# A change to a kernel

A Trainium2 kernel in Tile for eight cores. Each change is traced through the code before it is run; then its result is given, and at the end why.

## The inputs

From the reference program:

~~~python
kernel_name = 'mk_sandwich_d1_jaxref_r8_a5c188'
~~~

The reference program's inputs, by name, type and shape, before any split over the cores:

~~~text
L0_attn_query: bfloat16 [32, 256, 128]
L0_attn_Wq: bfloat16 [128, 128]
L0_attn_Wk: bfloat16 [128, 128]
L0_attn_Wv: bfloat16 [128, 128]
L0_attn_Wo: bfloat16 [128, 128]
L0_attn_bo: bfloat16 [128]
L0_ffn_router_w: bfloat16 [128, 8]
L0_ffn_router_b: bfloat16 [8]
L0_ffn_w1: bfloat16 [8, 128, 512]
L0_ffn_b1: bfloat16 [8, 512]
L0_ffn_w2: bfloat16 [8, 512, 128]
L0_ffn_b2: bfloat16 [8, 128]
L0_ffn_ow1: bfloat16 [128, 512]
L0_ffn_ob1: bfloat16 [512]
L0_ffn_ow2: bfloat16 [512, 128]
L0_ffn_ob2: bfloat16 [128]
~~~

## The kernel

This version passes the check below. Parts that the changes do not touch are left out, as marked.

~~~python
import numpy as np
import concourse.bass as bass
import concourse.tile as tile
from concourse import mybir
from concourse.replica_groups import PhysicalAddress, get_dma_mask_from_physical, logical_to_physical_core_id
F32 = mybir.dt.float32
I32 = mybir.dt.int32
F16 = mybir.dt.float16
BF16 = mybir.dt.bfloat16
ACT = mybir.ActivationFunctionType
OP = mybir.AluOpType
AX = mybir.AxisListType
D = 128
E = 8
CAP = 160
HID = 512
NS = 10
SHIFT = 8.0
DLO = 2.0 ** -17.5
DHI = 1e8
EPS = 1e-5
def input_shard_spec():
    return {}
def _tables():
    p = np.arange(128)
    m = p % 64
    half = p // 64
    d8 = p % 8
    inv = (1.0 / 10000.0 ** (np.arange(0, 8, 2, dtype=np.float32) / 8)).astype(np.float32)
    ang = np.arange(256, dtype=np.float32)[None, :] * inv[d8 % 4][:, None]
    cos = np.cos(ang)
    sin = np.sin(ang) * np.where(d8 < 4, -1.0, 1.0)[:, None]
    rope = np.concatenate([cos, sin], 1).astype(np.float16)
    mm = np.arange(64)[None, :]
    pp = p[:, None]
    f0 = (pp > mm)
    pk = np.where(pp < 64, mm >= pp, pp > 64 + mm)
    dd = mm >= (pp % 64)
    mask = np.concatenate([np.tile(f0, (1, 4)), np.tile(pk, (1, 4)), np.tile(dd, (1, 8))], 1).astype(np.float16)
    ident = np.eye(128, dtype=np.float16)
    utri = ((half[:, None] == half[None, :]) & (p[:, None] < p[None, :])).astype(np.float16)
    sel = np.zeros((128, 2, 128), np.float16)
    for pr in range(2):
        for h in range(2):
            sel[h * 64:(h + 1) * 64, pr, 2 * pr + h] = 1
    jm = np.zeros((128, 4), np.float32)
    for j in range(4):
        jm[:, j] = ((p // 8) % 4 == j)
    lb = 2 * np.arange(2)[:, None] + half[None, :]
    base = np.tile((8 * lb).reshape(1, 256), (128, 1)).astype(np.float16)
    gkey = np.full((8, 128), 1000, np.float32)
    for c in range(8):
        for r in range(8):
            gkey[c, r * 16:r * 16 + 4] = 8 * np.arange(4) + r - c
    selloc = np.zeros((128, 256), np.float16)
    selloc[0:4] = np.arange(4)[:, None] < lb.reshape(1, 256)
    iota = np.tile(np.arange(NS * 128, dtype=np.float16)[None], (128, 1))
    slotid = np.zeros((128, NS), np.float32)
    for s in range(NS):
        slotid[:, s] = s * 160 + p if s < E else (4 * (s - E) + p // 32) * 160 + 128 + p % 32
    eL = np.tile(np.arange(E).astype(np.float32)[None], (128, 1))
    erev = np.tile((E - np.arange(E)).astype(np.float32)[None], (128, 1))
    tq = 64 * np.arange(4)[None, :] + m[:, None]
    rmax = 1.0 / (DLO * np.minimum(tq + 1, 128))
    f32 = np.concatenate([jm, slotid, eL, erev, rmax], 1).astype(np.float32)
    f16 = np.concatenate([rope, ident, mask], 1)
    f16b = np.concatenate([utri, sel.reshape(128, 256), base, selloc, iota], 1)
    kk = np.arange(256)[None, None, :]
    amask = np.where((kk <= tq[:, :, None]) & (kk > tq[:, :, None] - 128), 0.0, -1e30).astype(np.float32).reshape(128, 1024)
    return f32, f16, f16b, gkey, amask
def kernel(tc, ins, outs):
    nc = tc.nc
# ... lines 73 to 81 left out
    with ExitStack() as es:
        cp = es.enter_context(tc.tile_pool(name="const", bufs=1))
        wk = es.enter_context(tc.tile_pool(name="work", bufs=2))
        epst = cp.tile([128, 1], F32, name="epst")
        nc.vector.memset(epst[:], EPS)
        nshift = cp.tile([128, 1], F32, name="nshift")
        nc.vector.memset(nshift[:], -SHIFT)
        warm = cp.tile([128, 1], F32, name="warm")
        pid = nc.sync.partition_id()
        x = [cp.tile([128, 4, D], BF16, name=f"x{pr}") for pr in range(2)]
        qv = query.rearrange("(l c) (k m) d -> l c m k d", c=8, m=64)
        for pr in range(2):
            for bp in range(2):
                nc.sync.dma_start(out=x[pr][bp * 64:(bp + 1) * 64], in_=qv[2 * pr + bp, bass.ds(pid, 1)][0])
        xr = [cp.tile([128, 4, D], BF16, name=f"xr{pr}") for pr in range(2)]
        wsb = cp.tile([128, 4, D], BF16, name="wsb")
        for i, n in enumerate(["Wq", "Wk", "Wv", "Wo"]):
            nc.scalar.dma_start(out=wsb[:, i, :], in_=ins["L0_attn_" + n][:, :])
        c16 = cp.tile([128, 512 + 128 + 1024], F16, name="c16")
# ... lines 101 to 103 left out
        c32 = cp.tile([128, 4 + NS + 20], F32, name="c32")
        nc.scalar.dma_start(out=c32[:], in_=t_f32[:, :])
        nc.scalar.dma_start(out=c16[:, 640:1664], in_=t_f16[:, 640:1664])
        bz = cp.tile([128, 128 + 8 + 128], BF16, name="bz")
        nc.gpsimd.memset(bz[:], 0.0)
        nc.sync.dma_start(out=bz[0:1, 0:128], in_=ins["L0_attn_bo"][:].unsqueeze(0))
        nc.sync.dma_start(out=bz[0:1, 128:136], in_=ins["L0_ffn_router_b"][:].unsqueeze(0))
        nc.sync.dma_start(out=bz[0:1, 136:264], in_=ins["L0_ffn_ob2"][:].unsqueeze(0))
        be = cp.tile([128, HID + 128], BF16, name="be")
        nc.gpsimd.memset(be[:], 0.0)
        nc.sync.dma_start(out=be[0:E, 0:HID], in_=ins["L0_ffn_b1"][:, :])
        nc.sync.dma_start(out=be[0:E, HID:HID + 128], in_=ins["L0_ffn_b2"][:, :])
        rw = cp.tile([128, E], BF16, name="rw")
        nc.sync.dma_start(out=rw[:], in_=ins["L0_ffn_router_w"][:, :])
        c16b = cp.tile([128, 128 + 768 + NS * 128], F16, name="c16b")
        nc.sync.dma_start(out=c16b[:], in_=t_f16b[:, :])
        gkey = cp.tile([128, 1], F32, name="gkey")
        nc.sync.dma_start(out=gkey[:], in_=t_gkey[bass.ds(pid, 1), :].rearrange("o p -> p o"))
        b1n = cp.tile([4, 128], BF16, name="b1n")
        nc.sync.dma_start(out=b1n[:], in_=ins["L0_ffn_ob1"][:].rearrange("(c p) -> c p", p=128))
        ow1 = cp.tile([128, HID], BF16, name="ow1")
        nc.sync.dma_start(out=ow1[:], in_=ins["L0_ffn_ow1"][:, :])
        ow2 = cp.tile([128, 4, D], BF16, name="ow2")
        nc.sync.dma_start(out=ow2[:], in_=ins["L0_ffn_ow2"][:].rearrange("(c p) d -> p c d", p=128))
        qr_ = query.rearrange("(l c) (m k) d -> l c m k d", c=8, k=4)
        for pr in range(2):
            for bp in range(2):
                nc.sync.dma_start(out=xr[pr][bp * 64:(bp + 1) * 64], in_=qr_[2 * pr + bp, bass.ds(pid, 1)][0])
        w1 = cp.tile([128, E, HID], BF16, name="w1")
        nc.sync.dma_start(out=w1[:], in_=ins["L0_ffn_w1"][:].rearrange("e d h -> d e h"))
        w2 = cp.tile([128, E, 4, D], BF16, name="w2")
        nc.sync.dma_start(out=w2[:], in_=ins["L0_ffn_w2"][:].rearrange("e (c p) d -> p e c d", p=128))
        cosT = c16[:, 0:256]
        sinT = c16[:, 256:512]
        ident = c16[:, 512:640]
        mask = c16[:, 640:1664]
        utri = c16b[:, 0:128]
        sel = c16b[:, 128:384].rearrange("p (i c) -> p i c", i=2)
        base = c16b[:, 384:640]
        selloc = c16b[:, 640:896]
        iota = c16b[:, 896:896 + NS * 128]
        jm = c32[:, 0:4]
        slotid = c32[:, 4:4 + NS]
        eL = c32[:, 4 + NS:12 + NS]
        erev = c32[:, 12 + NS:20 + NS]
        rmax = c32[:, 20 + NS:24 + NS]
        ones = cp.tile([128, 128], F16, name="ones")
        nc.gpsimd.memset(ones[:], 1.0)
        PIECES = ((0, 2), (2, 2), (4, 2), (6, 2))
        allo = [cp.tile([128, 8, n, D], BF16, name=f"allo{i}") for i, (_, n) in enumerate(PIECES)]
        identb = cp.tile([128, 128], BF16, name="identb")
        nc.vector.tensor_copy(identb[:], ident)
        V0 = [cp.tile([128, 16, 9], F16, name=f"V0_{b}") for b in range(4)]
        V1 = [cp.tile([128, 16, 9], F16, name=f"V1_{b}") for b in range(4)]
        Vp = [cp.tile([128, 16, 2, 9], F16, name=f"Vp_{b}") for b in range(4)]
        Vd = [cp.tile([128, 8, 2, 9], F16, name=f"Vd_{b}") for b in range(4)]
        kTs = [cp.tile([128, 4, 2, 4, 64], F16, name=f"kT{pr}") for pr in range(2)]
        nc.vector.memset(kTs[0][:], 0.0)
        nc.gpsimd.memset(kTs[1][:], 0.0)
        for b in range(4):
            nc.gpsimd.memset(V0[b][:, :, 8:9], 1.0)
            nc.gpsimd.memset(V1[b][:, :, 8:9], 1.0)
            for t in (Vp[b], Vd[b]):
                nc.gpsimd.memset(t[:], 0.0)
                nc.gpsimd.memset(t[0:64, :, 0, 8:9], 1.0)
                nc.gpsimd.memset(t[64:128, :, 1, 8:9], 1.0)
        x2 = cp.tile([128, 8, D], F32, name="x2")
        xn2T = cp.tile([128, 8, 128], F16, name="xn2T")
        magic = cp.tile([128, 1], F32, name="magic")
        nc.gpsimd.memset(magic[:], float(0x5F3759DF))
        def ln_stats(src, n, tag, act=False):
            v = nc.vector
            st = wk.tile([128, n, 6], F32, name="st" + tag)
            mv = wk.tile([128, n, 2], F32, name="mv" + tag)
            for i in range(n):
                v.bn_stats(st[:, i, :], src[:, i, :])
            for i in range(n):
                v.bn_aggr(mv[:, i, :], st[:, i, :])
            if act:
                r = wk.tile([128, n], F32, name="lr" + tag)
                nc.scalar.activation(r[:], mv[:, :, 1], ACT.Sqrt, bias=epst[:])
                y = wk.tile([128, n], F32, name="ly" + tag)
                v.reciprocal(y[:], r[:])
                return mv, y
            t = wk.tile([128, n], F32, name="lt" + tag)
            v.tensor_scalar(t[:], mv[:, :, 1], EPS, None, OP.add)
            y = wk.tile([128, n], F32, name="ly" + tag)
            v.tensor_scalar(y[:].bitcast(I32), t[:].bitcast(I32), -0.5, magic[:], OP.mult, OP.add)
            a = wk.tile([128, n], F32, name="la" + tag)
            for _ in range(2):
                v.tensor_tensor(a[:], y[:], y[:], OP.mult)
                v.scalar_tensor_tensor(a[:], a[:], -0.5, t[:], OP.mult, OP.mult)
                v.scalar_tensor_tensor(y[:], a[:], 1.5, y[:], OP.add, OP.mult)
            return mv, y
        def ln_shift(st, n, tag):
            nm = wk.tile([128, n], F32, name="nm" + tag)
            nc.vector.scalar_tensor_tensor(nm[:], st[0][:, :, 0], -1.0, st[1][:], OP.mult, OP.mult)
            return nm
        def ln_apply_act(dst, src, st, nm, i):
            nc.scalar.activation(dst, src, ACT.Identity, bias=nm[:, i:i + 1], scale=st[1][:, i:i + 1])
        def ln_apply(dst, src, st, i):
            mv, y = st
            nc.vector.tensor_scalar(dst, src, mv[:, i, 0:1], y[:, i:i + 1], OP.subtract, OP.mult)
        psS = es.enter_context(tc.tile_pool(name="psS", bufs=3, space=bass.MemoryType.PSUM))
        psO = es.enter_context(tc.tile_pool(name="psO", bufs=1, space=bass.MemoryType.PSUM))
        psM = es.enter_context(tc.tile_pool(name="psM", bufs=3, space=bass.MemoryType.PSUM))
        pp = es.enter_context(tc.tile_pool(name="pp", bufs=3))
        mp = es.enter_context(tc.tile_pool(name="mp", bufs=1))
        def bank(name, dt=F32):
            return psM.tile([128, 4, 128], dt, name=name, tag="m")
        wT = cp.tile([128, 6, D], F16, name="wT")
        bo16 = cp.tile([128, D], F16, name="bo16")
        nc.gpsimd.memset(bo16[:], 0.0)
        def weights():
            pw = bank("pw", BF16)
            for i in range(3):
                nc.tensor.transpose(pw[:, i, :], wsb[:, i, :], identb[:])
            for i, dst in ((1, 2), (0, 0)):
                nc.scalar.copy(wT[:, dst, :], pw[:, i, :])
                src = pw[:, i, :].rearrange("p (h t r) -> p h t r", h=16, t=2)
                rot = wT[:, dst + 1, :].rearrange("p (h t r) -> p h t r", h=16, t=2)
                nc.scalar.copy(rot[:, :, 0, :], src[:, :, 1, :])
                nc.scalar.copy(rot[:, :, 1, :], src[:, :, 0, :])
            nc.scalar.copy(wT[:, 4, :], pw[:, 2, :])
        def out_weights():
            pw = bank("pw", BF16)
            nc.tensor.transpose(pw[:, 3, :], wsb[:, 3, :], identb[:])
            ws = wk.tile([128, 1], F32, name="ws")
            nc.vector.tensor_reduce(ws[:], pw[:, 3, :], AX.X, OP.add)
            nc.vector.tensor_scalar(ws[:], ws[:], -1.0 / D, None, OP.mult)
            nc.scalar.activation(wT[:, 5, :], pw[:, 3, :], ACT.Identity, bias=ws[:])
            bs = wk.tile([1, 1], F32, name="bs")
            nc.vector.tensor_reduce(bs[:], bz[0:1, 0:128], AX.X, OP.add)
            nc.vector.tensor_scalar(bs[:], bs[:], -1.0 / D, None, OP.mult)
            nc.vector.tensor_scalar(bo16[0:1, :], bz[0:1, 0:128], bs[:], None, OP.add)
        qm = [cp.tile([128, 4, 2, 4, 64], F16, name=f"qm{pr}") for pr in range(2)]
        kT = kTs
        tab = c16[:, 0:512].rearrange("p (r q m) -> p r q m", r=2, q=4)
        xns = [cp.tile([128, 4, D], F16, name=f"xn{pr}") for pr in range(2)]
        def first_norm(pr):
            lnA = ln_stats(x[pr], 4, "A", pr == 0)
            for i in range(4):
                ln_apply(xns[pr][:, i, :], x[pr][:, i, :], lnA, i)
        def prep(pr):
# ... lines 248 to 251 left out
            xnT = wk.tile([128, 2, 4, 64], F16, name="xnT")
# ... lines 253 to 258 left out
            for bp in range(2):
                for which in (2, 0):
                    pq = psM.tile([128, 2, 4, 64], F32, name="pq", tag="m")
                    for r in range(2):
                        nc.tensor.matmul(pq[:, r], wT[:, which + r, :], xnT[:, bp], start=True, stop=True)
                    t = wk.tile([128, 2, 4, 64], F16, name="t")
# ... lines 265 to 270 left out
                    else:
                        qr = wk.tile([128, 4, 64], F16, name="qr")
# ... lines 273 to 279 left out
                values(pr, bp, xnT)
        def values(pr, bp, xnT):
            b = 2 * pr + bp
            pv0 = bank("pv0")
# ... lines 284 to 298 left out
        sc = float(1.0 / np.sqrt(8.0))
        def expo(dst, src):
            nc.scalar.activation(dst[:].rearrange("p a b -> p (a b)"), src[:], ACT.Exp, bias=nshift[:], scale=sc)
        def attend(pr, o2, bps):
# ... lines 303 to 305 left out
            for bp in bps:
                b = 2 * pr + bp
                rows = slice(bp * 64, bp * 64 + 64)
                SD = psS.tile([128, 512], F32, name="SD", tag="s")
# ... lines 310 to 313 left out
                PD = pp.tile([128, 8, 64], F16, name="PD")
# ... lines 315 to 318 left out
                for g in range(4):
                    SA = psS.tile([128, 512], F32, name="SA", tag="s")
                    SB = psS.tile([128, 512], F32, name="SB", tag="s")
# ... lines 322 to 331 left out
                    PA = pp.tile([128, 8, 64], F16, name="PA")
                    PB = pp.tile([128, 8, 64], F16, name="PB")
# ... lines 334 to 349 left out
        def obanks():
            return [psO.tile([128, 2, 16, 9], F32, name=n, tag=n) for n in ("oA", "oB")]
        rdt = [cp.tile([128, 4, 16], F32, name=f"rd{pr}") for pr in range(2)]
        okt = cp.tile([128, 2, 64], F16, name="okt")
        at = [cp.tile([128, 4, 16, 8], F16, name=f"at{pr}") for pr in range(2)]
        def normal(pr, o2):
            for hf, o in ((0, o2[0]), (1, o2[1])):
                rd = rdt[pr][:, 2 * hf:2 * hf + 2]
                nc.vector.reciprocal(rd, o[:, :, :, 8])
                nc.vector.tensor_tensor(at[pr][:, 2 * hf:2 * hf + 2], o[:, :, :, 0:8],
                                        rd.unsqueeze(3).to_broadcast([128, 2, 16, 8]), OP.mult)
        def suits(pr):
            c1 = wk.tile([128, 4, 16], F32, name="c1")
            nc.vector.tensor_tensor(c1[:], rdt[pr][:], rmax.unsqueeze(2).to_broadcast([128, 4, 16]), OP.is_le)
            nc.vector.scalar_tensor_tensor(okt[:, pr], rdt[pr][:].rearrange("p a b -> p (a b)"), 1.0 / DHI,
                                           c1[:].rearrange("p a b -> p (a b)"), OP.is_ge, OP.mult)
        def with_max(pr):
            am = sp.tile([128, 4, 256], F32, name="am")
            nc.sync.dma_start(out=am[:].rearrange("p a b -> p (a b)"), in_=t_amask[:, :])
            with tc.For_i(0, 16) as h:
                qh = sp.tile([128, 8, 64], F16, name="qh")
                kh = sp.tile([128, 8, 64], F16, name="kh")
                nc.vector.tensor_copy(kh[:], kT[pr][:].rearrange("p g b a m -> p g (b a) m")[:, bass.ds(h // 4, 1)][:, 0])
                nc.vector.tensor_copy(qh[:], qm[pr][:].rearrange("p j b a m -> p j (b a) m")[:, bass.ds(h % 4, 1)][:, 0])
                vh = sp.tile([128, 2, 2, 9], F16, name="vh")
# ... lines 375 to 377 left out
                S = sp.tile([128, 4, 256], F32, name="S")
                for q2 in range(2):
                    ps = psS.tile([128, 2, 256], F32, name="ps", tag="s")
# ... lines 381 to 385 left out
                mxs = sp.tile([128, 4], F32, name="mxs")
                nc.vector.tensor_reduce(mxs[:], S[:], AX.X, OP.max)
                nc.vector.tensor_tensor(S[:], S[:], mxs[:].unsqueeze(2).to_broadcast([128, 4, 256]), OP.subtract)
                P = sp.tile([128, 4, 256], F16, name="P")
                nc.scalar.activation(P[:].rearrange("p a b -> p (a b)"), S[:].rearrange("p a b -> p (a b)"), ACT.Exp, scale=sc)
                pt8 = psS.tile([128, 8, 128], F16, name="pt8", tag="s")
# ... lines 392 to 394 left out
                PT = sp.tile([128, 8, 128], F16, name="PT")
                nc.vector.tensor_copy(PT[:], pt8[:])
                po9 = psS.tile([128, 4, 9], F32, name="po9", tag="s")
# ... lines 398 to 403 left out
                rs = sp.tile([128, 4], F32, name="rs")
                nc.vector.reciprocal(rs[:], po9[:, :, 8])
                ah = sp.tile([128, 4, 8], F16, name="ah")
                nc.vector.tensor_tensor(ah[:], po9[:, :, 0:8], rs[:].unsqueeze(2).to_broadcast([128, 4, 8]), OP.mult)
                nc.vector.tensor_copy(at[pr][:, :, bass.ds(h, 1), :][:, :, 0, :], ah[:])
        xn2t = [cp.tile([128, 4, D], F16, name=f"xn2_{pr}") for pr in range(2)]
        def post(pr):
            pa = bank("pa", F16)
            aT = wk.tile([128, 4, 128], F16, name="aT")
# ... lines 413 to 425 left out
            return po
        def first_stats(pr, po):
            lnB = ln_stats(po, 4, "B", pr == 1)
            return lnB
        def add_back(pr, po, lnB):
            xs = x2[:, pr * 4:pr * 4 + 4, :]
            if pr == 0:
                for i in range(4):
                    nc.scalar.activation(xs[:, i, :], po[:, i, :], ACT.Copy, scale=lnB[1][:, i:i + 1])
                for hf in (slice(0, 2), slice(2, 4)):
                    nc.gpsimd.tensor_tensor(xs[:, hf], xs[:, hf], xr[pr][:, hf], OP.add)
                return
            for i in range(4):
                nc.vector.scalar_tensor_tensor(xs[:, i, :], po[:, i, :], lnB[1][:, i:i + 1], xr[pr][:, i, :], OP.mult, OP.add)
        def second_stats(pr):
            lnC = ln_stats(x2[:, pr * 4:pr * 4 + 4, :], 4, "C", True)
            return lnC, ln_shift(lnC, 4, "C") if pr == 0 else None
        def second_norm(pr, st):
            lnC, nmC = st
            xs, xn2 = x2[:, pr * 4:pr * 4 + 4, :], xn2t[pr]
            for i in ((0, 2, 1, 3), (0, 1, 2, 3))[pr]:
                if pr == 0 and i >= 2:
                    nc.gpsimd.tensor_scalar(xn2[:, i, :], xs[:, i, :], lnC[0][:, i, 0:1], lnC[1][:, i:i + 1], OP.subtract, OP.mult)
                elif pr == 0:
                    ln_apply_act(xn2[:, i, :], xs[:, i, :], lnC, nmC, i)
                else:
                    ln_apply(xn2[:, i, :], xs[:, i, :], lnC, i)
        def second_turn(pr):
            for hf, ii in ((0, (0, 1)), (1, (2, 3))):
                pt = psM.tile([128, 2, 128], F16, name="pt", tag="m")
                for k, i in enumerate(ii):
                    nc.tensor.transpose(pt[:, k, :], xn2t[pr][:, i, :], ident)
                (nc.vector.tensor_copy if hf and pr else nc.scalar.copy)(xn2T[:, pr * 4 + 2 * hf:pr * 4 + 2 * hf + 2, :], pt[:])
        ho = mp.tile([128, 4, 1024], F16, name="ho")
        yov = mp.tile([128, 8, D], F16, name="yov")
        b1T = mp.tile([128, 4], F32, name="b1T")
        def overflow(pr):
            xf = xn2T[:, pr * 4:pr * 4 + 4, :].rearrange("p a b -> p (a b)")
            for c in range(4):
                ph = (psS, psM)[pr].tile([128, 512], F32, name="ph", tag="sm"[pr])
                nc.tensor.matmul(ph[:], ow1[:, c * 128:(c + 1) * 128], xf, start=True, stop=True)
                nc.scalar.activation(ho[:, c, pr * 512:(pr + 1) * 512], ph[:], ACT.Relu, bias=b1T[:, c:c + 1])
        def overflow2(pr):
            pv = psO.tile([128, 4, D], F32, name="pov", tag=("oA", "oB")[pr])
            for i in range(4):
                for c in range(4):
                    nc.tensor.matmul(pv[:, i, :], ho[:, c, pr * 512 + i * 128:pr * 512 + (i + 1) * 128], ow2[:, c, :], start=(c == 0), stop=False)
                nc.tensor.matmul(pv[:, i, :], ones[:], bz[:, 136:264], start=False, stop=True)
            nc.scalar.copy(yov[:, pr * 4:pr * 4 + 4, :], pv[:])
        first_norm(0)
        weights()
# ... lines 477 to 497 left out
        okm = cp.tile([128, 1], F16, name="okm")
        nc.vector.tensor_reduce(okm[:], okt[:].rearrange("p a b -> p (a b)"), AX.X, OP.min)
        pk1 = bank("pk1")
        nc.tensor.matmul(pk1[0:1, 0, 0:1], okm[:], ones[:, 0:1], start=True, stop=True)
        flag = cp.tile([1, 1], I32, name="flag")
        nc.vector.tensor_scalar(flag[:], pk1[0:1, 0, 0:1], 127.5, None, OP.is_lt)
        unsafe = nc.values_load(flag[0:1, 0:1], min_val=0, max_val=1,
                                skip_runtime_bounds_check_because="the comparison above writes 0 or 1")
        add_back(1, po1, first_stats(1, po1))
        add_back(0, po0, ln0)
# ... lines 508 to 513 left out
        with tc.If(unsafe != 0, preferred_fallthrough_block=False):
            with tc.tile_pool(name="sp", bufs=1) as sp:
# ... lines 516 to 521 left out
        if True:
            pl = psM.tile([128, 8, 8], F32, name="pl", tag="m")
            for i in range(8):
                nc.tensor.matmul(pl[:, i, :], xn2T[:, i, :], rw[:], start=True, stop=False)
                nc.tensor.matmul(pl[:, i, :], ones[:], bz[:, 128:136], start=False, stop=True)
            mx = mp.tile([128, 8], F32, name="mx")
            nc.vector.tensor_reduce(mx[:], pl[:], AX.X, OP.max)
            oh = mp.tile([128, 8, 8], F32, name="oh")
            nc.vector.tensor_tensor(oh[:], pl[:], mx[:].unsqueeze(2).to_broadcast([128, 8, 8]), OP.is_equal)
            nc.vector.tensor_tensor(oh[:], oh[:], erev.unsqueeze(1).to_broadcast([128, 8, 8]), OP.mult)
            nc.vector.tensor_reduce(mx[:], oh[:], AX.X, OP.max)
            nc.vector.tensor_tensor(oh[:], erev.unsqueeze(1).to_broadcast([128, 8, 8]),
                                    mx[:].unsqueeze(2).to_broadcast([128, 8, 8]), OP.is_equal)
            ohb = mp.tile([128, 8, 8], F16, name="ohb")
            nc.vector.tensor_copy(ohb[:], oh[:])
            pc = psM.tile([128, 8], F32, name="pc", tag="m")
            for i in range(8):
                nc.tensor.matmul(pc[:], sel[:, i // 4, :], ohb[:, i, :], start=(i == 0), stop=(i == 7))
            cnt = mp.tile([128, 8], F16, name="cnt")
            nc.vector.tensor_copy(cnt[:], pc[:])
            gc = mp.tile([128, 8], F16, name="gc")
            with tc.collective(replica_groups=[list(range(8))], shared_outs=[gc[:]], sems=1) as cc:
                (recv,) = cc.sems
                inc = cc.remote_dma_broadcast_einops(gc[:], cnt[0:16, :], remote_sem=recv, repeat="R p f -> S (R p) f")
                cc.wait_inc(recv, inc, acquire=[gc[:]])
            esel = cp.tile([128, E, 160], F16, name="esel")
            nc.gpsimd.tensor_copy(esel[:, 0, 0:1], gc[:, 0:1])
            nc.gpsimd.tensor_copy(esel[:], ident[:, 0:E].unsqueeze(2).to_broadcast([128, E, 160]))
            esr = cp.tile([128, 2, 4, 32], F16, name="esr")
            nc.gpsimd.tensor_copy(esr[:, 0, 0, 0:1], gc[:, 0:1])
            nc.gpsimd.tensor_copy(esr[:].rearrange("p a b c -> p (a b) c"), ident[:, 0:E].unsqueeze(2).to_broadcast([128, E, 32]))
            for t in allo:
                nc.gpsimd.tensor_copy(t[:, 0, 0, 0:1], gc[:, 0:1])
                nc.gpsimd.memset(t[:], 0.0)
            cum = mp.tile([128, 2, 4, 8], F32, name="cum")
            oh4 = oh[:].rearrange("p (a k) e -> p a k e", a=2)
            nc.vector.tensor_copy(cum[:, :, 0, :], oh4[:, :, 0, :])
            for k in range(1, 4):
                nc.vector.tensor_tensor(cum[:, :, k, :], cum[:, :, k - 1, :], oh4[:, :, k, :], OP.add)
            def ranks(dst, before, cn):
                pk = psM.tile([128, 2, 8], F32, name="pk", tag="m")
                for pr in range(2):
                    for k in range(4):
                        nc.tensor.matmul(pk[:, pr, :], utri, ohb[:, pr * 4 + k, :], start=(k == 0), stop=False)
                    nc.tensor.matmul(pk[:, pr, :], before[:, pr * 128:(pr + 1) * 128], cn[:], start=False, stop=True)
                tmp = wk.tile([128, 2, 4, 8], F32, name="tmp")
                for pr in range(2):
                    nc.vector.tensor_tensor(tmp[:, pr], cum[:, pr], pk[:, pr, :].unsqueeze(1).to_broadcast([128, 4, 8]), OP.add)
                nc.vector.tensor_tensor(tmp[:], tmp[:], oh4, OP.mult)
                nc.vector.tensor_reduce(dst[:], tmp[:].rearrange("p a k e -> p (a k) e"), AX.X, OP.add)
            loc = mp.tile([128, 8], F32, name="loc")
            ranks(loc, selloc, cnt)
            overflow(0)
            overflow(1)
            overflow2(0)
            overflow2(1)
            eof = mp.tile([128, 8], F32, name="eof")
            tmp2 = mp.tile([128, 8, 8], F32, name="tmp2")
            nc.vector.tensor_tensor(tmp2[:], oh[:], eL.unsqueeze(1).to_broadcast([128, 8, 8]), OP.mult)
            nc.vector.tensor_reduce(eof[:], tmp2[:], AX.X, OP.add)
            slot = mp.tile([128, 8], F32, name="slot")
            far = mp.tile([128, 8], F32, name="far")
            nc.vector.tensor_scalar(eof[:], eof[:], 160.0, -1.0, OP.mult, OP.add)
            nc.vector.tensor_scalar(far[:], loc[:], 160.5, 2047.0, OP.is_gt, OP.mult)
            nc.vector.tensor_tensor(slot[:], eof[:], loc[:], OP.add)
            nc.vector.tensor_tensor(slot[:], slot[:], far[:], OP.max)
            xe = mp.tile([128, NS * 128], F16, name="xe")
            pgs = [psS.tile([128, 512], F32, name=f"pg{c}", tag="s") for c in range(3)]
            for i in range(8):
                t = mp.tile([128, NS * 128], F16, name=f"ohs{i}")
                nc.vector.tensor_scalar(t[:], iota, slot[:, i:i + 1], None, OP.is_equal)
                for c in range(3):
                    cn = (512, 512, 256)[c]
                    nc.tensor.matmul(pgs[c][:, 0:cn], xn2t[i // 4][:, i % 4, :], t[:, c * 512:c * 512 + cn], start=(i == 0), stop=(i == 7))
            nc.scalar.copy(xe[:, 0:512], pgs[0][:])
            nc.vector.tensor_copy(xe[:, 512:1024], pgs[1][:])
            nc.scalar.copy(xe[:, 1024:1280], pgs[2][:, 0:256])
            gsel = mp.tile([128, 256], F16, name="gsel")
            nc.vector.tensor_scalar(gsel[:], base, gkey[:], None, OP.is_gt)
            rk = mp.tile([128, 8], F32, name="rk")
            ranks(rk, gsel, gc)
            nval = mp.tile([128, 8], F32, name="nval")
            nc.vector.tensor_scalar(nval[:], rk[:], float(CAP) + 0.5, None, OP.is_gt)
            yon = mp.tile([128, 8, D], F16, name="yon")
            for i in range(8):
                nc.gpsimd.tensor_scalar(yon[:, i, :], yov[:, i, :], nval[:, i:i + 1], None, OP.mult)
            slotv = mp.tile([128, 8], F32, name="slotv")
            nc.vector.scalar_tensor_tensor(slotv[:], nval[:], 2047.0, slot[:], OP.mult, OP.max)
            srow = mp.tile([128, 8, 128], F16, name="srow")
            for hf in range(2):
                pd = psM.tile([128, 512], F32, name="pd", tag="m")
                for i in range(4):
                    dg = wk.tile([128, 128], F16, name="dg")
                    nc.vector.tensor_scalar(dg[:], ident, slotv[:, hf * 4 + i:hf * 4 + i + 1], None, OP.mult)
                    nc.tensor.matmul(pd[:, i * 128:(i + 1) * 128], ones[:], dg[:], start=True, stop=True)
                nc.scalar.copy(srow[:, hf * 4:hf * 4 + 4, :].rearrange("p a b -> p (a b)"), pd[:])
            he = mp.tile([128, 32, 160], F16, name="he")
            hev = he[:].rearrange("p (e c) k -> p c e k", c=4)
            for c in range(4):
                for gi, (e0, n) in enumerate(((0, 3), (3, 3), (6, 2))):
                    ph = psS.tile([128, 512], F32, name="phe", tag="s")
                    pv3 = ph[:, 0:480].rearrange("p (u k) -> p u k", u=3)
                    nc.tensor.matmul(ph[:, 0:n * 160], be[:, c * 128:(c + 1) * 128], esel[:, e0:e0 + n, :].rearrange("p a b -> p (a b)"),
                                     start=True, stop=False, skip_group_check=True)
                    for e in range(e0, e0 + n):
                        nc.tensor.matmul(pv3[:, e - e0, :], w1[:, e, c * 128:(c + 1) * 128], xe[:, e * 160:(e + 1) * 160], start=False, stop=True,
                                         skip_group_check=True)
                    if gi != 1:
                        nc.scalar.activation(hev[:, c, e0:e0 + n, :], pv3[:, 0:n], ACT.Relu)
                    else:
                        nc.vector.tensor_scalar(hev[:, c, e0:e0 + n, :], pv3[:, 0:n], 0.0, None, OP.max)
            ohT = mp.tile([128, NS, 1024], F16, name="ohT")
            for t in range(NS):
                nc.vector.tensor_scalar(ohT[:, t, :], srow[:].rearrange("p a b -> p (a b)"), slotid[:, t:t + 1], None, OP.is_equal)
            y = mp.tile([128, NS, D], F16, name="y")
            for s0 in range(0, NS, 4):
                n = min(4, NS - s0)
                py = psM.tile([128, 4, D], F32, name="py", tag="m")
                for s in range(s0, s0 + n):
                    o = py[:, s - s0, :]
                    if s < E:
                        nc.tensor.matmul(o, esel[:, s, 0:128], be[:, HID:HID + 128], start=True, stop=False)
                        for c in range(4):
                            nc.tensor.matmul(o, he[:, 4 * s + c, 0:128], w2[:, s, c, :], start=False, stop=(c == 3))
                    else:
                        nc.tensor.matmul(o, esr[:, s - E].rearrange("p a b -> p (a b)"), be[:, HID:HID + 128], start=True, stop=False, skip_group_check=True)
                        for c in range(4):
                            for q in range(4):
                                e = 4 * (s - E) + q
                                nc.tensor.matmul(py[32 * q:32 * q + 32, s - s0, :], he[:, 4 * e + c, 128:160], w2[:, e, c, :], start=False, stop=(c == 3),
                                                 tile_position=(0, 32 * q), skip_group_check=True)
                nc.scalar.copy(y[:, s0:s0 + n, :], py[:, 0:n, :])
            fin = []
            for pi, (i0, n) in enumerate(PIECES):
                f = (psM if pi % 2 else psS).tile([128, n, D], F32, name=f"f{pi}", tag="ms"[1 - pi % 2])
                for k in range(n):
                    i = i0 + k
                    for t in range(NS):
                        nc.tensor.matmul(f[:, k, :], ohT[:, t, i * 128:(i + 1) * 128], y[:, t, :], start=(t == 0), stop=False)
                    nc.tensor.matmul(f[:, k, :], ident, yon[:, i, :], start=False, stop=True)
                lnF = ln_stats(f, n, f"F{pi}", True)
                nmF = ln_shift(lnF, n, f"F{pi}")
                fn = mp.tile([128, n, D], BF16, name=f"fin{pi}")
                for k in range(n):
                    ft = wk.tile([128, D], F32, name="ft")
                    nc.scalar.activation(ft[:], x2[:, i0 + k, :], ACT.Identity, bias=nmF[:, k:k + 1])
                    nc.vector.scalar_tensor_tensor(fn[:, k, :], f[:, k, :], lnF[1][:, k:k + 1], ft[:], OP.mult, OP.add)
                fin.append(fn)
            np_ = len(PIECES)
            with tc.collective(replica_groups=[list(range(8))], shared_outs=[t[:] for t in allo], sems=np_) as cc:
                for arm in tc.SwitchCoreId([mybir.EngineType.Pool], n=128):
                    rank = arm.logical % 8
                    node = arm.node_id_4
                    root = logical_to_physical_core_id(arm.logical - rank, node)
                    to = PhysicalAddress.from_phys(root, node_id=node)
                    def mask_of(r):
                        return get_dma_mask_from_physical(logical_to_physical_core_id(arm.logical - rank + r, node), root)
                    for pi in range(np_):
                        cc.remote_dma(allo[pi][:, rank].rearrange("p k d -> p (k d)"), fin[pi][:].rearrange("p k d -> p (k d)"),
                                      remote_sem=cc.sems[pi], pid=to.pnc, routing_id=to.rid, dma_engine_mask=mask_of(rank))
                    if rank == 0:
                        for pi in range(np_):
                            cc.wait_inc(cc.sems[pi], sum(mask_of(r).bit_count() for r in range(8)), acquire=[allo[pi][:]])
            ov = out.rearrange("(l c) (m k) d -> l m c (k d)", c=8, k=4)
            for pi, (i0, n) in enumerate(PIECES):
                k0 = i0 % 4
                for bp in range(2):
                    eng = nc.sync
                    eng.dma_start(out=ov[2 * (i0 // 4) + bp][:, :, k0 * D:(k0 + n) * D],
                                  in_=allo[pi][bp * 64:(bp + 1) * 64].rearrange("p r k d -> p r (k d)"))
~~~

## The check

Each version is built for the chip and then run in the instruction-level simulator with its race detector on. The run must end, and the outputs must be finite and agree with the reference within bounds. A version can fail by a data race, a semaphore race, a deadlock, NaN or inf, wrong values, a read of memory that it has not written, or a refusal by the build. The simulator fills memory that was never written with NaN and refuses most reads of bytes that still belong to an earlier tile. Tile gives a tile its slot at its first write; tiles of one tag take their slots in the order in which the code first writes them, while other ready work may be reordered; a deadlock over slots is found when the kernel is built.

## Change 1, to the kernel above

~~~diff
--- before.py
+++ after.py
@@ -64,7 +64,8 @@
     rmax = 1.0 / (DLO * np.minimum(tq + 1, 128))
     f32 = np.concatenate([jm, slotid, eL, erev, rmax], 1).astype(np.float32)
     f16 = np.concatenate([rope, ident, mask], 1)
-    f16b = np.concatenate([utri, sel.reshape(128, 256), base, selloc, iota], 1)
+    first = ((p % 16) < 2).astype(np.float16)[:, None]
+    f16b = np.concatenate([utri, sel.reshape(128, 256), base, selloc, iota, first], 1)
     kk = np.arange(256)[None, None, :]
     amask = np.where((kk <= tq[:, :, None]) & (kk > tq[:, :, None] - 128), 0.0, -1e30).astype(np.float32).reshape(128, 1024)
     return f32, f16, f16b, gkey, amask
@@ -115,7 +116,7 @@
         nc.sync.dma_start(out=be[0:E, HID:HID + 128], in_=ins["L0_ffn_b2"][:, :])
         rw = cp.tile([128, E], BF16, name="rw")
         nc.sync.dma_start(out=rw[:], in_=ins["L0_ffn_router_w"][:, :])
-        c16b = cp.tile([128, 128 + 768 + NS * 128], F16, name="c16b")
+        c16b = cp.tile([128, 128 + 768 + NS * 128 + 1], F16, name="c16b")
         nc.sync.dma_start(out=c16b[:], in_=t_f16b[:, :])
         gkey = cp.tile([128, 1], F32, name="gkey")
         nc.sync.dma_start(out=gkey[:], in_=t_gkey[bass.ds(pid, 1), :].rearrange("o p -> p o"))
@@ -142,6 +143,7 @@
         base = c16b[:, 384:640]
         selloc = c16b[:, 640:896]
         iota = c16b[:, 896:896 + NS * 128]
+        first = c16b[:, 896 + NS * 128:897 + NS * 128]
         jm = c32[:, 0:4]
         slotid = c32[:, 4:4 + NS]
         eL = c32[:, 4 + NS:12 + NS]
@@ -550,9 +552,14 @@
             esr = cp.tile([128, 2, 4, 32], F16, name="esr")
             nc.gpsimd.tensor_copy(esr[:, 0, 0, 0:1], gc[:, 0:1])
             nc.gpsimd.tensor_copy(esr[:].rearrange("p a b c -> p (a b) c"), ident[:, 0:E].unsqueeze(2).to_broadcast([128, E, 32]))
-            for t in allo:
-                nc.gpsimd.tensor_copy(t[:, 0, 0, 0:1], gc[:, 0:1])
-                nc.gpsimd.memset(t[:], 0.0)
+            pf = psM.tile([1, 8], F32, name="pf", tag="m")
+            nc.tensor.matmul(pf[:], first, gc[:], start=True, stop=True)
+            fmin = mp.tile([1, 1], F32, name="fmin")
+            nc.vector.tensor_reduce(fmin[:], pf[:], AX.X, OP.min)
+            flag2 = cp.tile([1, 1], I32, name="flag2")
+            nc.vector.tensor_scalar(flag2[:], fmin[:], float(CAP) - 0.5, None, OP.is_lt)
+            room = nc.values_load(flag2[0:1, 0:1], min_val=0, max_val=1,
+                                  skip_runtime_bounds_check_because="the comparison above writes 0 or 1")
             cum = mp.tile([128, 2, 4, 8], F32, name="cum")
             oh4 = oh[:].rearrange("p (a k) e -> p a k e", a=2)
             nc.vector.tensor_copy(cum[:, :, 0, :], oh4[:, :, 0, :])
@@ -587,12 +594,21 @@
             nc.vector.tensor_tensor(slot[:], slot[:], far[:], OP.max)
             xe = mp.tile([128, NS * 128], F16, name="xe")
             pgs = [psS.tile([128, 512], F32, name=f"pg{c}", tag="s") for c in range(3)]
-            for i in range(8):
-                t = mp.tile([128, NS * 128], F16, name=f"ohs{i}")
+            def gather(pool, i):
+                t = pool.tile([128, NS * 128], F16, name=f"ohs{i}")
                 nc.vector.tensor_scalar(t[:], iota, slot[:, i:i + 1], None, OP.is_equal)
                 for c in range(3):
                     cn = (512, 512, 256)[c]
-                    nc.tensor.matmul(pgs[c][:, 0:cn], xn2t[i // 4][:, i % 4, :], t[:, c * 512:c * 512 + cn], start=(i == 0), stop=(i == 7))
+                    nc.tensor.matmul(pgs[c][:, 0:cn], xn2t[i // 4][:, i % 4, :], t[:, c * 512:c * 512 + cn], start=(i == 0), stop=(i % 4 == 3),
+                                     skip_group_check=True)
+            for i in range(4):
+                gather(mp, i)
+            with tc.If(room != 0, preferred_fallthrough_block=False):
+                with tc.tile_pool(name="sg", bufs=1) as sg:
+                    for i in range(4, 8):
+                        gather(sg, i)
+            for t in allo[2:]:
+                nc.gpsimd.memset(t[:], 0.0)
             nc.scalar.copy(xe[:, 0:512], pgs[0][:])
             nc.vector.tensor_copy(xe[:, 512:1024], pgs[1][:])
             nc.scalar.copy(xe[:, 1024:1280], pgs[2][:, 0:256])
@@ -603,18 +619,25 @@
             nval = mp.tile([128, 8], F32, name="nval")
             nc.vector.tensor_scalar(nval[:], rk[:], float(CAP) + 0.5, None, OP.is_gt)
             yon = mp.tile([128, 8, D], F16, name="yon")
-            for i in range(8):
+            for i in range(4):
                 nc.gpsimd.tensor_scalar(yon[:, i, :], yov[:, i, :], nval[:, i:i + 1], None, OP.mult)
             slotv = mp.tile([128, 8], F32, name="slotv")
             nc.vector.scalar_tensor_tensor(slotv[:], nval[:], 2047.0, slot[:], OP.mult, OP.max)
-            srow = mp.tile([128, 8, 128], F16, name="srow")
-            for hf in range(2):
+            def slot_rows(pool, hf):
+                srow = pool.tile([128, 512], F16, name="srow")
                 pd = psM.tile([128, 512], F32, name="pd", tag="m")
                 for i in range(4):
                     dg = wk.tile([128, 128], F16, name="dg")
                     nc.vector.tensor_scalar(dg[:], ident, slotv[:, hf * 4 + i:hf * 4 + i + 1], None, OP.mult)
                     nc.tensor.matmul(pd[:, i * 128:(i + 1) * 128], ones[:], dg[:], start=True, stop=True)
-                nc.scalar.copy(srow[:, hf * 4:hf * 4 + 4, :].rearrange("p a b -> p (a b)"), pd[:])
+                nc.scalar.copy(srow[:], pd[:])
+                return srow
+            def slot_onehots(pool, srow):
+                ohT = pool.tile([128, NS, 512], F16, name="ohT")
+                for t in range(NS):
+                    nc.vector.tensor_scalar(ohT[:, t, :], srow[:], slotid[:, t:t + 1], None, OP.is_equal)
+                return ohT
+            srow = slot_rows(mp, 0)
             he = mp.tile([128, 32, 160], F16, name="he")
             hev = he[:].rearrange("p (e c) k -> p c e k", c=4)
             for c in range(4):
@@ -630,9 +653,58 @@
                         nc.scalar.activation(hev[:, c, e0:e0 + n, :], pv3[:, 0:n], ACT.Relu)
                     else:
                         nc.vector.tensor_scalar(hev[:, c, e0:e0 + n, :], pv3[:, 0:n], 0.0, None, OP.max)
-            ohT = mp.tile([128, NS, 1024], F16, name="ohT")
-            for t in range(NS):
-                nc.vector.tensor_scalar(ohT[:, t, :], srow[:].rearrange("p a b -> p (a b)"), slotid[:, t:t + 1], None, OP.is_equal)
+            ohT = slot_onehots(mp, srow)
+            for t in allo[:2]:
+                nc.vector.memset(t[:], 0.0)
+            def last_norm(pool, pi, f, st):
+                i0, n = PIECES[pi]
+                lnF, nmF = st
+                fn = pool.tile([128, n, D], BF16, name=f"fin{pi}")
+                for k in range(n):
+                    ft = wk.tile([128, D], F32, name="ft")
+                    nc.scalar.activation(ft[:], x2[:, i0 + k, :], ACT.Identity, bias=nmF[:, k:k + 1])
+                    nc.vector.scalar_tensor_tensor(fn[:, k, :], f[:, k, :], lnF[1][:, k:k + 1], ft[:], OP.mult, OP.add)
+                return fn
+            def last_stats(pi, f):
+                n = PIECES[pi][1]
+                lnF = ln_stats(f, n, f"F{pi % 2}", True)
+                return lnF, ln_shift(lnF, n, f"F{pi % 2}")
+            def combine(pool, pi, ohT):
+                i0, n = PIECES[pi]
+                f = (psM if pi % 2 else psS).tile([128, n, D], F32, name=f"f{pi % 2}", tag="ms"[1 - pi % 2])
+                for k in range(n):
+                    i = i0 + k
+                    for t in range(NS):
+                        nc.tensor.matmul(f[:, k, :], ohT[:, t, (i % 4) * 128:(i % 4 + 1) * 128], y[:, t, :], start=(t == 0), stop=False)
+                    nc.tensor.matmul(f[:, k, :], ident, yon[:, i, :], start=False, stop=True)
+                return last_norm(pool, pi, f, last_stats(pi, f))
+            ov = out.rearrange("(l c) (m k) d -> l m c (k d)", c=8, k=4)
+            def deliver(pis, bufs, fins):
+                with tc.collective(replica_groups=[list(range(8))], shared_outs=[t[:] for t in bufs], sems=len(pis)) as cc:
+                    for arm in tc.SwitchCoreId([mybir.EngineType.Pool], n=128):
+                        rank = arm.logical % 8
+                        node = arm.node_id_4
+                        root = logical_to_physical_core_id(arm.logical - rank, node)
+                        to = PhysicalAddress.from_phys(root, node_id=node)
+                        def mask_of(r):
+                            return get_dma_mask_from_physical(logical_to_physical_core_id(arm.logical - rank + r, node), root)
+                        for sem, b, f in zip(cc.sems, bufs, fins):
+                            cc.remote_dma(b[:, rank].rearrange("p k d -> p (k d)"), f[:].rearrange("p k d -> p (k d)"),
+                                          remote_sem=sem, pid=to.pnc, routing_id=to.rid, dma_engine_mask=mask_of(rank))
+                        if rank == 0:
+                            for sem, b in zip(cc.sems, bufs):
+                                cc.wait_inc(sem, sum(mask_of(r).bit_count() for r in range(8)), acquire=[b[:]])
+                for pi, b in zip(pis, bufs):
+                    i0, n = PIECES[pi]
+                    k0 = i0 % 4
+                    for bp in range(2):
+                        nc.sync.dma_start(out=ov[2 * (i0 // 4) + bp][:, :, k0 * D:(k0 + n) * D],
+                                          in_=b[bp * 64:(bp + 1) * 64].rearrange("p r k d -> p r (k d)"))
+            early = []
+            for pi in (2, 3):
+                yp = yov[:, PIECES[pi][0]:PIECES[pi][0] + 2, :]
+                early.append(last_norm(mp, pi, yp, last_stats(pi, yp)))
+            deliver((2, 3), allo[2:], early)
             y = mp.tile([128, NS, D], F16, name="y")
             for s0 in range(0, NS, 4):
                 n = min(4, NS - s0)
@@ -651,41 +723,14 @@
                                 nc.tensor.matmul(py[32 * q:32 * q + 32, s - s0, :], he[:, 4 * e + c, 128:160], w2[:, e, c, :], start=False, stop=(c == 3),
                                                  tile_position=(0, 32 * q), skip_group_check=True)
                 nc.scalar.copy(y[:, s0:s0 + n, :], py[:, 0:n, :])
-            fin = []
-            for pi, (i0, n) in enumerate(PIECES):
-                f = (psM if pi % 2 else psS).tile([128, n, D], F32, name=f"f{pi}", tag="ms"[1 - pi % 2])
-                for k in range(n):
-                    i = i0 + k
-                    for t in range(NS):
-                        nc.tensor.matmul(f[:, k, :], ohT[:, t, i * 128:(i + 1) * 128], y[:, t, :], start=(t == 0), stop=False)
-                    nc.tensor.matmul(f[:, k, :], ident, yon[:, i, :], start=False, stop=True)
-                lnF = ln_stats(f, n, f"F{pi}", True)
-                nmF = ln_shift(lnF, n, f"F{pi}")
-                fn = mp.tile([128, n, D], BF16, name=f"fin{pi}")
-                for k in range(n):
-                    ft = wk.tile([128, D], F32, name="ft")
-                    nc.scalar.activation(ft[:], x2[:, i0 + k, :], ACT.Identity, bias=nmF[:, k:k + 1])
-                    nc.vector.scalar_tensor_tensor(fn[:, k, :], f[:, k, :], lnF[1][:, k:k + 1], ft[:], OP.mult, OP.add)
-                fin.append(fn)
-            np_ = len(PIECES)
-            with tc.collective(replica_groups=[list(range(8))], shared_outs=[t[:] for t in allo], sems=np_) as cc:
-                for arm in tc.SwitchCoreId([mybir.EngineType.Pool], n=128):
-                    rank = arm.logical % 8
-                    node = arm.node_id_4
-                    root = logical_to_physical_core_id(arm.logical - rank, node)
-                    to = PhysicalAddress.from_phys(root, node_id=node)
-                    def mask_of(r):
-                        return get_dma_mask_from_physical(logical_to_physical_core_id(arm.logical - rank + r, node), root)
-                    for pi in range(np_):
-                        cc.remote_dma(allo[pi][:, rank].rearrange("p k d -> p (k d)"), fin[pi][:].rearrange("p k d -> p (k d)"),
-                                      remote_sem=cc.sems[pi], pid=to.pnc, routing_id=to.rid, dma_engine_mask=mask_of(rank))
-                    if rank == 0:
-                        for pi in range(np_):
-                            cc.wait_inc(cc.sems[pi], sum(mask_of(r).bit_count() for r in range(8)), acquire=[allo[pi][:]])
-            ov = out.rearrange("(l c) (m k) d -> l m c (k d)", c=8, k=4)
-            for pi, (i0, n) in enumerate(PIECES):
-                k0 = i0 % 4
-                for bp in range(2):
-                    eng = nc.sync
-                    eng.dma_start(out=ov[2 * (i0 // 4) + bp][:, :, k0 * D:(k0 + n) * D],
-                                  in_=allo[pi][bp * 64:(bp + 1) * 64].rearrange("p r k d -> p r (k d)"))
+            fin = [combine(mp, pi, ohT) for pi in (0, 1)]
+            deliver((0, 1), allo[:2], fin)
+            with tc.If(room != 0, preferred_fallthrough_block=False):
+                with tc.tile_pool(name="sf", bufs=1) as sf:
+                    for i in range(4, 8):
+                        nc.gpsimd.tensor_scalar(yon[:, i, :], yov[:, i, :], nval[:, i:i + 1], None, OP.mult)
+                    ohT1 = slot_onehots(sf, slot_rows(sf, 1))
+                    more = [sf.tile([128, 8, n, D], BF16, name=f"more{i}") for i, (_, n) in enumerate(PIECES[2:])]
+                    for t in more:
+                        nc.vector.memset(t[:], 0.0)
+                    deliver((2, 3), more, [combine(sf, pi, ohT1) for pi in (2, 3)])
~~~

### Trace

1. The hunks in order.
 - `_tables`: column `first` appended to `f16b`.
 - `c16b` widened by one column; `first` slices it.
 - The `gc[:,0:1]` copies into `allo` and the Pool memsets are removed. Added: `pf` (psM tag "m"), `fmin`, `flag2`, register `room`.
 - `gather`: tiles 0–3 always, tiles 4–7 in an If with pool `sg`; memset of `allo[2:]` on Pool.
 - `yon` for 0–3 only; `srow` and `ohT` halved.
 - `allo[:2]` memset on Vector; helpers; an early delivery of pieces 2 and 3 from `yov`.
 - The end: `combine` for pieces 0 and 1, a delivery, then an If with pool `sf` that redoes pieces 2 and 3 into `more`.

2. Does the new column line up? 128+256+256+256+1280 = 2176 columns precede it. `896 + NS * 128` is 2176, and the tile has 128+768+1280+1 = 2177. The DMA of all of `c16b` writes it before the first read. The declaration of `t_f16b` is in left-out lines. The element starts at byte 4352, aligned for F16.

3. What does `pf` hold? `cnt` rows come from `sel`, where column `2*pr+h` is one, so rows 0–3 hold per-block counts and rows 4–15 are zero. `cnt[0:16]` of rank r lands in `gc` rows 16r..16r+15. With `p % 16 < 2`, the matmul sums l=0 and l=1 over all eight ranks. Counts up to 256 are exact in F16, and sums are formed in fp32. `pf` is one partition by eight, start and stop both set, and Vector reads PSUM legally. `flag2` is 1 if the smallest count is below 159.5.

4. Is the skip valid when `room` is 0? `gkey` gives 8*l + r - c and `base` gives 8*lb, so global order puts every l=0,1 block before every l=2,3 block. A token of tiles 4–7 has at least 160 predecessors of its expert, so its rank including itself is at least 161, and `nval` is 1 from `rk > 160.5`. `slotv` becomes 2047, its one-hot is zero, and `yon` would equal `yov`. The early result from `yov` alone is therefore exact. At a count of 160 the test 160 < 159.5 is false and rank 161 exceeds 160.5: the boundary agrees.

5. Could tiles 0–3 need anything from 4–7? `selloc` counts lower local blocks only, and `cum` runs over k in each pair, so slots for 0–3 do not depend on later tiles. Leaving 4–7 out of `xe` changes only slots that nobody selects.

6. Could the cores disagree on `room` and leave a peer waiting in a collective? `gc` is a broadcast of every rank's `cnt` in one order, `R p`; `first` is the same table. All eight compute the same bit, so all enter or skip together. The core-dependent `unsafe` branch holds no collective in its printed lines (some left out).

7. PSUM across the first If. `pgs[0..2]` fill the three psS slots. i=0 starts, i=3 stops; if taken, i=4 goes on with start=False and i=7 stops. The Trainium skill says last_mm has no effect and bits stay until another first_mm on that bank and quadrant. Nothing else can take those banks: the tiles are live until the `xe` copies, and the If body allocates no PSUM. Either path leaves a complete sum, and the columns 512, 512, 256 are all written. No slot cycle arises: `phe` tiles come after the copies.

8. psM and psS elsewhere. `pf` is released by one reduce, ahead of `pk`. In the last If, `pd` takes "m", then f0 takes "s" and f1 takes "m"; earlier holders all have their readers before the If. No tile waits on a later one.

9. Were the removed `gc` copies needed for safety? They made the memsets wait for the counts. The memsets must precede peers' writes to rank 0. `shared_outs` lists the buffers, and the collective's ready signals, which peers wait for, follow the memset as an earlier writer. `allo[2:]` is cleared before the early delivery, `allo[:2]` before the second, `more` before the third. Non-root cores store zeros, written in every case.

10. Who writes the early operands? `yov` 4–7 comes from `overflow2(1)`; `x2` is complete. `bn_stats` reads F16 in SBUF, as it read BF16 before. `scalar_tensor_tensor` takes F16 and F32 SBUF inputs, both starting at partition 0, so no quadrant mismatch. Tags F0 and F1 in `wk` have n=2 in every use.

11. `yon` 4–7 is written only in the last If. Its reader `combine` for i=4..7 is in the same If, after the Pool writes; with `room` 0 nobody reads it. `ohT1` indexes `(i % 4) * 128`: i=4 gives 0, i=7 gives 384..511 of 512. For pieces 0 and 1 it gives 0..511 likewise.

12. Do two stores of `out` race? Early stores and If stores of pieces 2 and 3 hit the same DRAM rows from the sync queue. The Trainium skill says one queue does not order DMAs, so a semaphore must; Tile tracks write-after-write accesses and emits it. The later store then wins.

13. Semaphores of the collectives. Early and main deliveries each ask for two. Increments could mix only if the same semaphores were handed to both while rank 0 still waits; each context requests its own `cc.sems`, and the wait totals are per delivery: the sum of eight masks' bit counts. The printed code does not show how a collective's semaphores are handed out, nor how one inside an If is balanced when skipped. That stays a risk, not a fault.

14. Space. `mp` loses 10240 (ohT) + 10240 (four ohs) + 1024 (srow) = 21504 bytes. `sf` takes 10240 + 1024 + 2*4096 + 2*512 = 20480, and `sg` takes 10240 and closes earlier. The sum does not grow.

15. Closures: `y` is assigned before `combine` is called, `fin` before the delivery; `PIECES[2:]` gives `more` two buffers matching two fins.

16. The forecast is a pass. The riskiest new access is the remote write into `more` inside the If; step 6 closes it through the common `gc`, and `shared_outs=[t[:] for t in bufs]` orders it after the memset. What remains is the builder's handling of a collective under a condition.

Verdict before the run: it passes the check (chance of passing: 70 in 100).

### Result

The version failed with a semaphore race.

~~~text
concourse.bass_interp.WorkerRaceCondition: Worker process crashed during simulation: 4 (exit code 1), 6 (exit code 1), 8 (exit code 1)
Worker 4 raised bass_rust.SemaphoreRace: core 5 (I-2354) increments semaphore 255:monotonic_255 from 34 to 36 and is ordered neither after Pool (I-1913)'s wait for it >= 32 nor after core 3 (I-1894) (incremented it to 18), core 6 (I-1894) (incremented it to 20), core 5 (I-1894) (incremented it to 22), core 4 (I-1894) (incremented it to 24), core 2 (I-1894) (incremented it to 26), core 0 (I-1894) (incremented it to 28), core 1 (I-1894) (incremented it to 30), core 7 (I-1894) (incremented it to 32), which that wait counted: on hardware it may land first and be what that wait saw instead.
(The other workers' errors are in this exception's `raised`, and on stderr.)
~~~

## Trying a fix

Worker 4's message (the other workers' errors are not printed) has eight cores adding 2 each, 18 to 32, by I-1894, and Pool's I-1913 waiting for 32; core 5's I-2354 then makes 34 into 36. `cc.wait_inc` executes nothing here, so these are likely ready signals: 16 for `gc`, 16 for the early `deliver`, then the next one. The `gc` broadcast reaches every core, so it orders the second round behind the first waits. `deliver((2, 3), allo[2:], early)` sends only to rank 0, so nothing tells core 5 that another core's wait has passed. The delivery inside the last If repeats the slip. A repair needs an exchange among all cores between rounds, or one round; one round adds no traffic and keeps the conditional work.

~~~diff
--- before.py
+++ after.py
@@ -705,5 +705,4 @@
                 yp = yov[:, PIECES[pi][0]:PIECES[pi][0] + 2, :]
                 early.append(last_norm(mp, pi, yp, last_stats(pi, yp)))
-            deliver((2, 3), allo[2:], early)
             y = mp.tile([128, NS, D], F16, name="y")
             for s0 in range(0, NS, 4):
@@ -725,5 +724,4 @@
                 nc.scalar.copy(y[:, s0:s0 + n, :], py[:, 0:n, :])
             fin = [combine(mp, pi, ohT) for pi in (0, 1)]
-            deliver((0, 1), allo[:2], fin)
             with tc.If(room != 0, preferred_fallthrough_block=False):
                 with tc.tile_pool(name="sf", bufs=1) as sf:
@@ -731,6 +729,5 @@
                         nc.gpsimd.tensor_scalar(yon[:, i, :], yov[:, i, :], nval[:, i:i + 1], None, OP.mult)
                     ohT1 = slot_onehots(sf, slot_rows(sf, 1))
-                    more = [sf.tile([128, 8, n, D], BF16, name=f"more{i}") for i, (_, n) in enumerate(PIECES[2:])]
-                    for t in more:
-                        nc.vector.memset(t[:], 0.0)
-                    deliver((2, 3), more, [combine(sf, pi, ohT1) for pi in (2, 3)])
+                    for pi, fn in zip((2, 3), early):
+                        nc.vector.tensor_copy(fn[:], combine(sf, pi, ohT1)[:])
+            deliver((0, 1, 2, 3), allo, fin + early)
~~~

Only the `gc` round and one delivery remain, as in the passing kernel, and the delivery's buffers are cleared, in the order of the code, after the first If, whose `room` comes from `gc`. The last If replaces both `early` tiles before the sends when `room` is 1; otherwise the tiles made from `yov` go out. `sf` loses 8192 bytes for `more`. The new risk is that the clears have no data edge to `gc`; the second round drew no printed complaint. Chance of passing: 80 in 100.

The patched version passed the check.

The run confirms that one final delivery, with the conditional recompute kept, passes; it was not run on a chip. The patch removes the race but orders more than needed: pieces 2 and 3 now leave after the last If, so the early overlap and `more` go. "A repair needs an exchange among all cores between rounds, or one round" is too narrow: different semaphores for neighbouring rounds would also serve. No other printed place needs mending.

## Why change 1 failed

The deciding rule is that another core's increment which a `>=` wait does not count must be ordered after that wait, or after the increments which that wait counted. In the passing kernel the copies ahead of the `allo` clears read `gc`, whose arrival from every peer came after that peer's first wait, and one delivery followed. The change put a third ready round behind the early delivery, which gives a core other than rank 0 no such proof.

On a chip, only the checker objects: core 5's third signal likely follows its own passed second barrier, so every core had already declared its buffers ready, even if a signal to core 3 was late (not run).

The trace in hindsight. Step 13 went wrong. It examined `cc.sems` and "the wait totals are per delivery", then left semaphore allocation as "a risk, not a fault". It never counted the ready signals, although step 9 mentions them. It also treated the totals as executed waits; by default `cc.wait_inc` only announces a count.

Step 9 asked only whether each clear precedes a peer's write. The opposite order, a next signal after a peer's previous wait, went unchecked. The printed code shows the gap: two deliveries in sequence, each with `to` fixed at the root, and `allo[:2]` cleared on Vector without any data that peers sent after the second barrier. The patched version has no delivery after a root-only one.

Step 16 placed the remaining risk in the conditional delivery, but the reported race lies between the two deliveries that every run made; the conditional one only repeated it.

Step 6's common branch and step 14's totals, 21504 and 20480 bytes, recount correctly. They do not bear on this race.

To carry over. When a change adds a collective after one in which not every core sends to every other, such as one that sends only to a root, check whether the two barriers share a semaphore. If they do, check for each core what orders its next ready signal after every peer's previous barrier wait, or after the signals which that wait counted.
